# A change to a kernel

A Trainium2 kernel in Tile for eight cores. Each change is traced through the code before it is run; then its result is given, and at the end why.

## The inputs

From the reference program:

~~~python
kernel_name = 'mk_xattn_ffn_d1_seqx_r4_87dd29'
~~~

The reference program's inputs, by name, type and shape, before any split over the cores:

~~~text
x: bfloat16 [4, 512, 512]
ctx_1024: bfloat16 [4, 512, 256]
L0_xattn_in_proj_w: bfloat16 [512, 256]
L0_xattn_conv_w: bfloat16 [512, 4]
L0_xattn_conv_b: bfloat16 [512]
L0_xattn_x_proj_w: bfloat16 [48, 512]
L0_xattn_dt_proj_w: bfloat16 [512, 16]
L0_xattn_dt_proj_b: bfloat16 [512]
L0_xattn_A_log: bfloat16 [512, 16]
L0_xattn_D: bfloat16 [512]
L0_ffn_w_gate: bfloat16 [2048, 512]
L0_ffn_w_up: bfloat16 [2048, 512]
L0_ffn_w_down: bfloat16 [512, 2048]
L0_ffn_ln_weight: bfloat16 [2048]
~~~

## The kernel

This version passes the check below. Parts that the changes do not touch are left out, as marked.

~~~python
from contextlib import nullcontext
from concourse import bass, mybir
BF = mybir.dt.bfloat16
F16 = mybir.dt.float16
F32 = mybir.dt.float32
ACT = mybir.ActivationFunctionType
OP = mybir.AluOpType
AX = mybir.AxisListType
RND = 1536.0
FLOOR = 1e-5 * 1e-5 ** 0.5
GROUP = [list(range(8))]
CH = [(0, 256), (256, 128), (384, 128)]
BIAS = {
}
FORM = {
}
class Lazy:
    def __init__(self, tile, ops=()):
        self.tile, self.ops = tile, ops
    def __getitem__(self, key):
        return Lazy(self.tile, self.ops + (("__getitem__", (key,), {}),))
    def __getattr__(self, name):
        if name not in ("rearrange", "unsqueeze", "broadcast_to", "bitcast"):
            raise AttributeError(name)
        return lambda *a, **k: Lazy(self.tile, self.ops + ((name, a, k),))
    def on(self, buf):
        ap = self.tile.view(buf)
        for name, a, k in self.ops:
            ap = getattr(ap, name)(*a, **k)
        return ap
    def ap_now(self):
        return self.on(self.tile.buf)
class Logical:
    def __init__(self, pool, shape, dtype, sample):
        self.pool, self.shape, self.dtype, self.buf, self.sample = pool, shape, dtype, None, sample
        self.users = []
# ... lines 37 to 51 left out
    def __init__(self, eng):
        self.eng, self.calls, self.reads, self.writes = eng, [], [], []
        self.cost, self.lat, self.bias, self.pipe, self.cols = 0.0, 0.0, 0.0, 0.0, []
        self.preds, self.succs, self.tiles = {}, [], []
        self.start = self.end = None
    def gap(self, p):
        if p.eng == self.eng:
            return p.lat + (0.13 if self.preds[p] == 2 and p.eng in "VSG" else 0.0)
        return p.lat + 0.17
class PeClock:
    TICK, BUSY, BASE = 3.4133, 3060, 21.4
    def __init__(self):
        self.tick, self.count, self.streak = 0, 0.0, 0
    def rate(self):
        return 0.000833 if not self.streak else 0.000417 if self.streak == 1 else 0.000513
    def run(self, start, work):
        t = start + self.BASE
        for cols, weight in work:
# ... lines 70 to 87 left out
class Recorder:
    def __init__(self, sched, key, eng):
        self.sched, self.key, self.eng = sched, key, eng
    def __getattr__(self, name):
        fn = getattr(self.eng, name)
        return lambda *a, **k: self.sched.add(self.key, name, fn, a, k)
def elems(ap):
    n = 1
    for _, c in ap.ap[1:]:
        n *= c
    return n
class Scheduler:
    def __init__(self):
        self.ops, self.group, self.pools = [], None, {}
    def pool(self, name, bufs):
        self.pools[name] = bufs
    def tile(self, pool, shape, dtype):
        return Lazy(Logical(pool, list(shape), dtype, self.pools[pool][0]))
    def __enter__(self):
        self.group = Op(None)
        return self
    def __exit__(self, *a):
        op, self.group = self.group, None
        if a[0] is None and op.calls:
            self.ops.append(op)
    def region(self, x):
        if isinstance(x, Lazy):
            ap, name = x.on(x.tile.sample), id(x.tile)
        else:
            ap, name = x, x.name
        if "DRAM" in str(ap.space):
            return (name, 0, 1, [(0, 1)]) if name.startswith("Cd") else None
        size = 4 if ap.dtype == F32 else 2
        dims = list(ap.ap)
        step = dims[0][0]
        p0, f0 = divmod(ap.offset, step)
        starts, run = [f0], 1
        for s, c in sorted(dims[1:]):
            if s == 0 or c == 1:
                continue
            if s <= run or len(starts) * c > 64:
                run = max(run, s * (c - 1) + run)
            else:
                starts = [q + s * i for q in starts for i in range(c)]
        return (name, p0, p0 + dims[0][1], [(q * size, (q + run) * size) for q in starts])
    def add(self, key, name, fn, args, kw, cost=None, lat=0.0, writes=None):
        is_ap = lambda x: isinstance(x, (Lazy, bass.AP))
        outs = list(writes) if writes is not None else [x for x in (kw.get("out"), kw.get("accum_out")) if is_ap(x)]
        ins = [v for k, v in kw.items() if k not in ("out", "accum_out") and is_ap(v)]
        if writes is None:
            rest = list(args)
            if "out" not in kw and rest and is_ap(rest[0]):
                outs.append(rest.pop(0))
            ins += [v for v in rest if is_ap(v)]
        else:
            ins += [v for v in args if is_ap(v) and all(v is not w for w in outs)]
        op = self.group or Op(key)
        op.eng = key
        op.calls.append((fn, args, kw))
        op.reads += [r for r in map(self.region, ins) if r]
        op.writes += [r for r in map(self.region, outs) if r]
        if key == "S":
            f = kw.get("func")
            if name == "preload_act_table_set":
                op.writes.append(("table", 0, 1, [(0, 1)]))
            elif f in (ACT.Exp, ACT.Ln, ACT.Silu):
                op.reads.append(("table", 0, 1, [(0, 1)]))
        if key == "T":
            op.writes += [(("bank", id(x.tile)), 0, 1, [(0, 1)]) for x in outs]
        for x in ins + outs:
            if isinstance(x, Lazy) and x.tile not in op.tiles:
                op.tiles.append(x.tile)
        scalars = sum(map(is_ap, args[2:4])) + is_ap(kw.get("scalar"))
        op.cost += self.price(key, name, ins, outs, kw, scalars) if cost is None else cost
        if key == "T":
            o, w = self.plain(outs[0]), kw.get("lhsT", ins[0])
            op.cols.append((elems(o) * (1.0 if o.ap[0][1] > 64 else 0.51), elems(o) * self.plain(w).ap[0][1] / 128.0))
        if name == "dma_start" or name == "exchange":
            o = self.plain(outs[0])
            op.pipe = o.ap[0][1] * elems(o) * (4 if o.dtype == F32 else 2) / (340e3 if name == "dma_start" else 360e3)
            op.pre, op.post, op.least = (1.0, 0.9, 1.3) if name == "dma_start" else (0.35, 0.35, 1.6)
            lat = op.pre + max(op.pipe + op.post, op.least) - 0.4
        op.lat = max(op.lat, lat)
        if self.group is None:
            self.ops.append(op)
    def either(self, *forms):
        n = len(self.ops)
        forms[FORM.get(n, 0)]()
        assert len(self.ops) == n + 1
    def plain(self, x):
        return x.on(x.tile.sample) if isinstance(x, Lazy) else x
    def price(self, key, name, ins, outs, kw, scalars=0):
        if name == "preload_act_table_set":
            return 1.3
        if name == "dma_start":
            return 0.4 if key != "G" else 0.7
        aps = [self.plain(x) for x in ins + outs]
        n = max(elems(a) for a in aps)
        wide = any(a.dtype == F32 and elems(a) > 4 for a in aps)
        psum = any("PSUM" in str(a.space) for a in aps)
        ptr = sum(elems(a) == 1 for a in map(self.plain, ins)) if n > 4 else 0
        if key == "V" and n <= 4 and name in ("tensor_scalar", "scalar_tensor_tensor"):
            ptr = scalars
        if key == "T":
            o = self.plain(outs[0])
            return elems(o) * (0.00052 if o.ap[0][1] > 64 else 0.00027) + 0.01
        if key == "S":
            return 0.115 + n / 1400.0 + 0.09 * (ptr > 0) + 0.09 * ("accum_out" in kw)
        if key == "G":
            return {"memset": 0.45, "affine_select": 0.1 + n * 0.0009}.get(name, 0.5 if n <= 4 else 0.08 + n * 0.00195)
        if name == "tensor_tensor_scan":
            return 0.05 + n / 480.0
        per = 1.0
        if name in ("tensor_copy", "tensor_scalar", "memset"):
            per = (0.5 if not psum else 1.0) if wide else (0.25 if not psum else 0.5)
        elif name == "tensor_tensor" and not wide and not psum:
            per = 0.5
        return 0.067 + 0.06 * ptr + n * per / 960.0
    def link(self):
        seen = {}
        for op in self.ops:
            for acc, wr in [(r, False) for r in op.reads] + [(w, True) for w in op.writes]:
                for (prev, q, pw) in seen.get(acc[0], ()):
                    if prev is op or not (wr or pw) or acc[1] >= q[2] or q[1] >= acc[2]:
                        continue
                    if any(a < d and c < b for a, b in acc[3] for c, d in q[3]):
                        kind = 2 if pw and not wr else 1
                        op.preds[prev] = max(op.preds.get(prev, 0), kind)
            for acc, wr in [(r, False) for r in op.reads] + [(w, True) for w in op.writes]:
                seen.setdefault(acc[0], []).append((op, acc, wr))
            for t in op.tiles:
                t.users.append(op)
        for op in self.ops:
            for p in op.preds:
                p.succs.append(op)
    def run(self):
        self.link()
        for op in reversed(self.ops):
            op.rank = op.cost + max((q.gap(op) + q.rank for q in op.succs), default=op.lat)
        for i, op in enumerate(self.ops):
            op.index, op.bias = i, BIAS.get(i, 0)
        free = dict.fromkeys("VSGT", 0.0)
        free["P"] = 0.0
        bufs = {p: [[b, None] for b in bs] for p, bs in self.pools.items()}
        left = {op: len(op.preds) for op in self.ops}
        ready = [op for op in self.ops if not op.preds]
        order = []
        clock, pipe = PeClock(), 0.0
        while ready:
            best = {}
            for op in ready:
                est = max([free[op.eng]] + [p.end + op.gap(p) for p in op.preds])
                ok = True
                for t in op.tiles:
                    if t.buf is None:
                        when = [self.freed(b) for b in bufs[t.pool]]
                        when = [w for w in when if w is not None]
                        if not when:
                            ok = False
                            break
                        est = max(est, min(when))
                if ok:
                    best.setdefault(op.eng, []).append((est, op))
            if not best:
                raise RuntimeError("no buffer for any ready instruction: " + str([(o.eng, o.index) for o in ready][:9]))
            picks = []
            for eng, c in best.items():
                t = min(e for e, _ in c)
                picks.append(max(((o.rank + o.bias, -e, o.index, e, o) for e, o in c if e <= t + 0.15), key=lambda z: z[:3]))
            _, _, _, est, op = min(picks, key=lambda z: z[3])
            for t in op.tiles:
                if t.buf is None:
                    cand = [(self.freed(b), i) for i, b in enumerate(bufs[t.pool])]
                    w, i = max((c for c in cand if c[0] is not None and c[0] <= est + 1e-9))
                    bufs[t.pool][i][1] = t
                    t.buf = bufs[t.pool][i][0]
            op.start, op.end = est, est + op.cost
            if op.eng == "T":
                op.end = clock.run(est, op.cols)
            free[op.eng] = op.end
            if op.pipe:
                begin = max(est + op.pre, pipe)
                pipe = begin + op.pipe
                op.lat = max(pipe + op.post, begin + op.least) - op.end
            order.append(op)
            ready.remove(op)
# ... lines 274 to 284 left out
    def freed(self, b):
        t = b[1]
        if t is None:
            return 0.0
        if any(u.end is None for u in t.users):
            return None
        return max(u.end for u in t.users) + 0.12
def input_shard_spec():
    full = ("core_a", "core_b", "hbm")
    return {
        "ctx_1024": (("core_b", "hbm"), None, None),
        "L0_xattn_dt_proj_w": ("core_a", None),
        "L0_xattn_dt_proj_b": ("core_a",),
        "L0_xattn_A_log": ("core_a", None),
        "L0_xattn_D": ("core_a",),
        "L0_ffn_w_gate": (full, None),
        "L0_ffn_w_up": (full, None),
        "L0_ffn_w_down": (None, full),
    }
def kernel(tc, ins, outs):
# ... lines 305 to 313 left out
    V, S, G, T, SP = nc.vector, nc.scalar, nc.gpsimd, nc.tensor, nc.sync
    with tc.sbuf_pool(name="sb", bufs=1) as sb, \
# ... lines 316 to 319 left out
        sc = None
        def psum(shape, dtype=F32):
            if sc:
                return sc.tile("ps", shape, dtype)
            return ps.tile(shape, dtype, name="ps_t", tag="ps_t")
        def psum2(shape):
            if sc:
                return sc.tile("pd", shape, F32)
            return pd.tile(shape, F32, name="dB", tag="dB")
        def const(shape, dtype, name, tag=None):
            return sb.tile(shape, dtype, name=name, tag=tag or name)
# ... lines 331 to 338 left out
        cc = collective.__enter__()
        sems = iter(cc.sems)
        def exchange_now(dst, src, **pattern):
            sem = next(sems)
            inc = cc.remote_dma_broadcast_einops(dst, src, remote_sem=sem, **pattern)
            cc.wait_inc(sem, inc, acquire=[dst])
# ... lines 345 to 359 left out
        def load(eng, dst, src, off):
            eng.dma_start(out=dst, in_=src[bass.ds(off, 256), :].rearrange("(c p) d -> p c d", p=128))
# ... lines 362 to 388 left out
        def diag(dst, src, base=0):
            G.affine_select(out=dst, in_=src, pattern=[[-1, 128]], compare_op=OP.is_equal,
                            fill=0.0, base=base, channel_multiplier=1)
        diag(idb[:], ones[:])
        G.dma_start(out=dtw[:], in_=dtw_d[:, :].rearrange("(c p) r -> p c r", p=128))
        G.dma_start(out=dtT[32:33, :, :], in_=dtb_d[:].rearrange("(o c p) -> o c p", o=1, c=2))
# ... lines 395 to 401 left out
        G.dma_start(out=al[:], in_=al_d[:, :].rearrange("(c p) r -> p c r", p=128))
        G.dma_start(out=Dv[:], in_=D_d[:].rearrange("(c p) -> p c", p=128))
# ... lines 404 to 410 left out
        idf = const([128, 128], F32, "idf")
        diag(idf[:], onesf[:])
        G.affine_select(out=swp[:, 0:64], in_=onesf[:, 0:64], pattern=[[-1, 64]], compare_op=OP.is_equal,
                        fill=0.0, base=-64, channel_multiplier=1)
        G.affine_select(out=swp[:, 64:128], in_=onesf[:, 0:64], pattern=[[-1, 64]], compare_op=OP.is_equal,
                        fill=0.0, base=0, channel_multiplier=1)
        dD = const([128, 2, 128], BF, "dD")
        G.affine_select(out=dD[:], in_=Dv[:].unsqueeze(2).broadcast_to([128, 2, 128]),
                        pattern=[[0, 2], [-1, 128]], compare_op=OP.is_equal,
                        fill=0.0, base=0, channel_multiplier=1)
        G.tensor_copy(idh[:], idb[:])
        G.tensor_scalar(nid[:], idb[:], -1.0, None, OP.mult)
        pair = const([128, 128], F32, "pair")
        G.tensor_copy(pair[:], idb[:])
        G.tensor_tensor(out=pair[:], in0=pair[:], in1=swp[:], op=OP.add)
# ... lines 426 to 429 left out
        for c in range(2):
            V.memset(dA1[:, c, :, :, 0:1], 0.0)
        def filler(ap, n):
            for _ in range(n):
                T.matmul(ap, lhsT=warm[:, 0:128], rhs=warm[:, 0:elems(ap.on(ap.tile.sample) if sc else ap)], start=True, stop=True,
                         skip_group_check=True)
# ... lines 436 to 440 left out
        def transpose_pair(dst, src, base, evac):
            pt = psum([128, 2, 2, 128], BF)
            for dc in range(2):
                for k in range(2):
                    T.transpose(pt[:, dc, k, :], src[:, base + k, dc * 128:dc * 128 + 128], idb[:])
            evac(dst[:, :, base * 128:base * 128 + 256], pt[:].rearrange("p a b c -> p a (b c)"))
# ... lines 447 to 450 left out
        def in_proj(c0, et, fill=0):
            p1 = psum([128, 256])
            filler(p1[:], fill)
            for dc in range(2):
                T.matmul(p1[:], lhsT=wiT[:, dc, et * 128:et * 128 + 128],
                         rhs=ctxT[:, dc, c0:c0 + 256], start=dc == 0, stop=dc == 1)
            V.tensor_copy(xs[:, et, 4 + c0:260 + c0], p1[:])
        nconv = [0]
        def conv(c0, et, fill=0):
            nconv[0] += 1
            if nconv[0] % 3:
                p2 = psum2([128, 1, 256])[:, 0, :]
            else:
                p2 = (sc.tile("py", [128, 2, 256], F32) if sc else py.tile([128, 2, 256], F32, name="ypt"))[:, 0, :]
            with sc or nullcontext():
                filler(p2, fill)
                for j in range(4):
                    T.matmul(p2, lhsT=dcw[:, et * 4 + j, :],
                             rhs=xs[:, et, 1 + j + c0:257 + j + c0], start=j == 0, stop=j == 3)
            S.activation(out=u[:, et, c0:c0 + 256], in_=p2, func=ACT.Silu, bias=cbf[:, et:et + 1])
# ... lines 471 to 476 left out
        def z_silu(et):
            S.activation(out=sz[:, et, :], in_=zx[:, et, :], func=ACT.Silu, scale=zrs[:, et:et + 1],
                         bias=znb[:, et:et + 1])
# ... lines 480 to 496 left out
        pt = psum([128, 4, 48], BF)
# ... lines 498 to 506 left out
        conv(256, 1)
        pt = psum([16, 2, 128], BF)
        for et in range(2):
            T.transpose(pt[:, et, :], dtw[:, et, :], idb[:])
        V.tensor_copy(dtT[0:16, :, :], pt[:])
        for et in range(2):
            V.bn_aggr(out=zmv[:, et, :], in_=zst[:, et, :])
        BTq = const([128, 4, 16, 4], BF, "BTq")
        dgB = [const([128, 2, 16, 128], BF, f"dgB{i}", f"t_dgB{i}") for i in range(2)]
        Cd = nc.dram_tensor("Cd", [16, 512], BF)
        Cb = const([128, 16, 512], BF, "Cb")
        delta = const([128, 2, 512], BF, "delta")
        du = const([128, 2, 512], BF, "du")
        duT = const([128, 4, 256], BF, "duT")
        def x_proj(c0):
            p1 = psum([32, 256])
            with sc or nullcontext():
                for et in range(4):
                    T.matmul(p1[:], lhsT=xpT[:, et, 0:32], rhs=u[:, et, c0:c0 + 256], start=et == 0, stop=et == 3)
            copies(xd[0:32, c0:c0 + 256], p1[:], V)
            SP.dma_start(out=Cd[:, c0:c0 + 256], in_=xd[16:32, c0:c0 + 256])
            for g in range(4 if c0 == 0 else 2):
                n = 4 if c0 == 0 else 8
                SP.dma_start(out=Cb[:, g * n:g * n + n, c0:c0 + 256],
                             in_=Cd[g * n:g * n + n, c0:c0 + 256].unsqueeze(0).broadcast_to([128, n, 256]))
        def b_proj(c0):
            p2 = psum([128, 2, 16])
            with sc or nullcontext():
                for k in range(2):
                    lc = c0 // 128 + k
                    for et in range(4):
                        T.matmul(p2[:, k, :], lhsT=u[:, et, lc * 128:lc * 128 + 128], rhs=xpT[:, et, 32:48],
                                 start=et == 0, stop=et == 3)
            lc = c0 // 128
            V.tensor_copy(BTq[:, lc:lc + 2, :, :], p2[:].unsqueeze(3).broadcast_to([128, 2, 16, 4]))
        def diag_B_vector(lc):
            V.tensor_tensor(out=dgB[lc // 2][:, lc % 2, :, :].rearrange("p n (a b) -> p n a b", b=4),
                            in0=idb[:].rearrange("p (a b) -> p a b", b=4).unsqueeze(1).broadcast_to([128, 16, 32, 4]),
                            in1=BTq[:, lc, :, :].unsqueeze(2).broadcast_to([128, 16, 32, 4]), op=OP.mult)
        def diag_B_pool(lc):
            G.affine_select(out=dgB[lc // 2][:, lc % 2, :, :], in_=BTq[:, lc, :, 0:1].broadcast_to([128, 16, 128]),
                            pattern=[[0, 16], [-1, 128]], compare_op=OP.is_equal,
                            fill=0.0, base=0, channel_multiplier=1)
        def dt_matmul(c0, et):
            p3 = psum([128, 256])
            T.matmul(p3[:], lhsT=dtT[:, et, :], rhs=xd[:, c0:c0 + 256], start=True, stop=True)
            return p3
        sm = [const([128, 256], F32, f"sm{i}") for i in range(2)]
        def softplus(c0, et, p3):
            S.activation(out=sm[et][:], in_=p3[:], func=ACT.Exp)
            S.activation(out=sm[et][:], in_=sm[et][:], func=ACT.Ln, bias=1.0)
            V.scalar_tensor_tensor(out=delta[:, et, c0:c0 + 256], in0=sm[et][:], scalar=80.0,
                                   in1=p3[:], op0=OP.min, op1=OP.max)
            V.tensor_tensor(out=du[:, et, c0:c0 + 256], in0=delta[:, et, c0:c0 + 256],
                            in1=u[:, et, c0:c0 + 256], op=OP.mult)
        def du_transpose(c0, et):
            lc = c0 // 128
            p4 = psum([128, 2, 128], BF)
            with sc or nullcontext():
                for k in range(2):
                    T.transpose(p4[:, k, :], du[:, et, (lc + k) * 128:(lc + k) * 128 + 128], idb[:])
            copies(duT[:, lc:lc + 2, et * 128:et * 128 + 128], p4[:], V)
        wst = const([128, 3], F32, "wst")
        def w_abs(m):
            V.tensor_reduce(out=wst[:, m:m + 1], in_=wraw[:, m, :], axis=AX.X, op=OP.add, apply_absolute_value=True)
        region = Scheduler()
        region.pool("ps", [ps.tile([128, 512], F32, name="ps_t", tag="ps_t") for _ in range(3)])
        region.pool("pd", [pd.tile([128, 1024], F32, name="dB", tag="dB") for _ in range(2)])
        region.pool("py", [py.tile([128, 512], F32, name="ypt")])
        for name, n, size, dt in (("st", 3, 1024, BF), ("pr", 2, 1024, BF), ("xq", 2, 512, F16),
                                  ("xqT", 2, 512, BF), ("ot", 2, 512, BF)):
            region.pool(name, [const([128, size], dt, f"{name}{i}") for i in range(n)])
        sc = region
        V, S, G, T, SP = (Recorder(sc, k, e) for k, e in zip("VSGTP", (V, S, G, T, SP)))
        def both(call, *engines):
            sc.either(*(lambda e=e: call(e) for e in engines))
        def copies(out, in_, first):
            v, a = lambda: V.tensor_copy(out, in_), lambda: S.copy(out, in_)
            sc.either(*((v, a) if first is V else (a, v)))
        def exchange(dst, src, **pattern):
            sc.add("G", "exchange", exchange_now, (dst, src), pattern, cost=0.4, writes=[dst])
        x_proj(0)
        V.tensor_scalar(zve[:], zmv[:, :, 1], 1e-5, None, OP.add)
        G.tensor_tensor(out=zrs[:], in0=zve[:], in1=mhalf[:, 0:2], op=OP.pow)
        conv(256, 2)
        b_proj(0)
        diag_B_pool(1)
        p3 = dt_matmul(0, 0)
        conv(256, 3)
        for et in range(2):
            V.scalar_tensor_tensor(out=znb[:, et:et + 1], in0=zmv[:, et, 0:1], scalar=-1.0, in1=zrs[:, et:et + 1],
# ... lines 598 to 604 left out
        diag_B_pool(2)
        S.activation(out=Aneg[:], in_=al[:], func=ACT.Exp)
        w_abs(0)
        w_abs(1)
# ... lines 609 to 615 left out
        for ci, (c0, Lc) in enumerate(CH):
# ... lines 617 to 620 left out
            for b in range(4):
                SP.dma_start(out=t[b * nr:b * nr + nr, :],
                             in_=x[b, c0:c0 + Lc, :].rearrange("(l r) d -> l r d", r=8)[:, bass.ds(pid, 1), :])
            xr.append(t)
        lnf = zx[:].rearrange("p a b -> p (a b)")
        for h in range(2):
            SP.dma_start(out=lnf[h * 64:h * 64 + 64, :],
                         in_=lnw_d[h * 1024:h * 1024 + 1024].partition_broadcast(64))
        wmean = const([128, 3], F32, "wmean")
        wth = const([128, 2, 3], F32, "wth")
        wi_hl = const([128, 3072], BF, "wpos")
# ... lines 632 to 636 left out
        def w_stats():
            p1 = psum([128, 24])
            T.matmul(p1[:], lhsT=onesf[:], rhs=wsg[:].rearrange("p r f -> p (r f)"), start=True, stop=True)
            V.tensor_reduce(out=wmean[:], in_=p1[:].rearrange("p (r f) -> p f r", f=3), axis=AX.X, op=OP.add)
            V.tensor_scalar(wmean[:], wmean[:], 1.0 / 1048576.0, 1e-5, OP.mult, OP.max)
            V.tensor_scalar(wth[:, 0, :], wmean[:], 0.5, None, OP.mult)
            V.tensor_scalar(wth[:, 1, :], wmean[:], -0.5, None, OP.mult)
        def w_tern(m):
            V.tensor_scalar(wpos[:, m, :], wraw[:, m, :], wth[:, 0, m:m + 1], None, OP.is_gt)
            V.tensor_scalar(wneg[:, m, :], wraw[:, m, :], wth[:, 1, m:m + 1], None, OP.is_lt)
        def w_send(m, half):
            pw = psum([128, 4, 128])
            with sc or nullcontext():
                for q in range(4):
                    if m < 2:
                        c = (q % 2) * 512 + (half * 2 + q // 2) * 128
                    else:
                        c = q * 256 + half * 128
                    T.matmul(pw[:, q, :], lhsT=wpos[:, m, c:c + 128], rhs=idb[:], start=True, stop=False)
                    T.matmul(pw[:, q, :], lhsT=wneg[:, m, c:c + 128], rhs=nid[:], start=False, stop=True)
            dst = wsA[:, m, half * 512:half * 512 + 512] if m < 2 else wsB[:, half * 512:half * 512 + 512]
            copies(dst, pw[:].rearrange("p a b -> p (a b)"), S if half else V)
        def w_gather(m):
            if m == 1:
                exchange(wallA[:], wsA[:].rearrange("p a b -> p (a b)"), repeat="R p f -> S p R f")
            else:
                exchange(wallB[:], wsB[:], repeat="R p f -> S p R f")
# ... lines 664 to 670 left out
        def make_dB(i, fill=1):
# ... lines 672 to 675 left out
            def group(fill):
                with sc or nullcontext():
                    filler(t[:, 0:hn, :].rearrange("p a b -> p (a b)"), fill)
                    for k in range(2):
                        n0 = g * n + k * hn
                        bank = t[:, k * hn:k * hn + hn, :]
                        if c > 0:
                            T.matmul(bank[:, :, 0], lhsT=idb[:], rhs=carry[:, c - 1, et, n0:n0 + hn], start=True, stop=False,
                                     skip_group_check=True)
                        nl = Lc // 128
                        for l in range(nl):
                            L = c0 // 128 + l
                            T.matmul(bank[:, :, l * 128:l * 128 + 128], lhsT=duT[:, L, et * 128:et * 128 + 128],
                                     rhs=dgB[L // 2][:, L % 2, n0:n0 + hn, :], start=c == 0 and l == 0, stop=l == nl - 1,
                                     skip_group_check=True)
            sc.either(*(lambda f=f: group(f) for f in {1: (1, 0, 2), 2: (2, 1, 0), 0: (0, 1, 2)}[fill]))
        def make_dA0(i):
            c, et, g, n = steps[i]
            a = dA0[i % 3]
            for k in range(n):
                S.activation(out=a[:, k, 1:256], in_=delta[:, et, 1:256], func=ACT.Exp,
                             scale=Aneg[:, et, g * n + k:g * n + k + 1])
        def make_dA1(et, n0, n1):
            for k in range(n0, n1):
                S.activation(out=dA1[:, :, et, k, 1:128],
                             in_=delta[:, et, 256:512].rearrange("p (c l) -> p c l", c=2)[:, :, 1:128],
                             func=ACT.Exp, scale=Aneg[:, et, k:k + 1])
        def make_dAc():
            for c in range(2):
                l = 256 + 128 * c
                V.tensor_tensor(out=dAc[:, c, :, :], in0=Aneg[:],
                                in1=delta[:, :, l:l + 1].broadcast_to([128, 2, 16]), op=OP.mult)
            S.activation(out=dAc[:], in_=dAc[:], func=ACT.Exp)
        def scan(i):
            c, et, g, n = steps[i]
            Lc = CH[c][1]
            a = dA0[i % 3][:] if c == 0 else dA1[:, c - 1, et, g * n:g * n + n, :]
            s = st[i] = sc.tile("st", [128, n, Lc], BF)
            V.tensor_tensor_scan(out=s[:].rearrange("p a b -> p (a b)"),
                                 data0=a.rearrange("p a b -> p (a b)"),
                                 data1=dB[i][:].rearrange("p a b -> p (a b)"),
                                 initial=0.0, op0=OP.mult, op1=OP.add)
        def keep_last(i):
            c, et, g, n = steps[i]
            if c < 2:
                V.tensor_copy(last[:, c, et, g * n:g * n + n], st[i][:, :, CH[c][1] - 1])
        def make_carry(c, et):
            V.tensor_tensor(out=carry[:, c, et, :], in0=last[:, c, et, :], in1=dAc[:, c, et, :], op=OP.mult)
        def times_C(i, eng):
            c, et, g, n = steps[i]
            c0, Lc = CH[c]
            p = pr[i] = sc.tile("pr", [128, n, Lc], BF)
            both(lambda e: e.tensor_tensor(out=p[:], in0=st[i][:], in1=Cb[:, g * n:g * n + n, c0:c0 + Lc], op=OP.mult),
                 eng, V if eng is G else G)
        def reduce_n(i):
            c, et, g, n = steps[i]
            c0, Lc = CH[c]
            if g == 0 and et == 0:
                ypt[c] = sc.tile("py", [128, 2, 256], F32)
            y = ypt[c][:, et, 0:Lc]
            with sc or nullcontext():
                if g == 0:
                    T.matmul(y, lhsT=dD[:, et, :], rhs=u[:, et, c0:c0 + Lc], start=True, stop=False)
                last = (g + 1) * n == 16
                for k in range(n):
                    T.matmul(y, lhsT=idb[:], rhs=pr[i][:, k, :], start=False, stop=last and k == n - 1)
        def gate(c, et):
            c0, Lc = CH[c]
            V.tensor_tensor(out=yz[c][:, :, et, :], in0=ypt[c][:, et, 0:Lc].rearrange("p (l s) -> p s l", s=8),
                            in1=sz[:, et, c0:c0 + Lc].rearrange("p (l s) -> p s l", s=8), op=OP.mult)
        def send_y(c):
            exchange(yzr[c][:], yz[c][:], rearrange="R p S t l -> S p t R l")
        sqs = const([128, 512], BF, "sqs", "t_sm")
        def shift(out, in_, first):
            v = lambda: V.tensor_scalar(out, in_, -RND, None, OP.add)
            a = lambda: S.activation(out=out, in_=in_, func=ACT.Copy, bias=-RND)
            sc.either(*((v, a) if first is V else (a, v)))
        def affine(out, in_, scale, bias):
            sc.either(lambda: V.tensor_scalar(out, in_, scale, bias, OP.mult, OP.add),
                      lambda: S.activation(out=out, in_=in_, func=ACT.Identity, scale=scale, bias=bias))
        class Ffn:
            def __init__(self, c):
                self.c, self.nr = c, CH[c][1] // 8
                self.fold = self.nr == 16
                self.W = 1024 if self.fold else 2048
                f = str(c)
                self.s = const([128, 32], F32, "fs" + f)
                self.t = const([128, 12], F32, "ft" + f)
                if c == 0:
                    self.h = dcw[:].rearrange("p a b -> p (a b)")
                    self.hl = wi_hl
                    self.hq = wn_hq[:].bitcast(F16)
                    self.hqT = xs[:].rearrange("p a b -> p (a b)").rearrange("p (q l) -> p q l", q=16)
                elif c == 1:
                    self.h = const([128, 1024], BF, "h1", "t_h1")
                    self.hl = const([128, 1024], BF, "hl1", "t_hl1")
                    self.hq = const([128, 1024], F16, "hq1", "t_hq1")
                    self.hqT = const([128, 8, 128], BF, "hqT1", "t_hqT1")
                else:
                    hh = wsA
                    self.h, self.hl = hh[:, 0, :], hh[:, 1, :]
                    self.hq = wsB[:].bitcast(F16)
                    self.hqT = u[:, 0:2, :].rearrange("p a b -> p (a b)").rearrange("p (q l) -> p q l", q=8)
                self.x1 = x1s[:, c, :]
                self.ln = lnf if self.fold else lnw
            def k(self, a, b=None):
                return self.s[:, a:a + 1 if b is None else b]
            def x_rows(self, two):
# ... lines 784 to 787 left out
                else:
                    self.px = [psum([128, 512])[:]]
                M = 4 * nr
                with sc or nullcontext():
                    for p in self.px:
                        for d in range(2 if self.fold else 1):
                            o = p[d * M:d * M + M, :]
                            T.matmul(o, lhsT=idb[:, :M], rhs=xr[c][:], start=True, stop=False, skip_group_check=True)
                            for h in range(2):
                                for t in range(2):
                                    e0 = (h * 2 + t) * 128
                                    T.matmul(o[:, e0:e0 + 128],
                                             lhsT=yzr[c][:, t, 4 * h:4 * h + 4, :].rearrange("p b l -> p (b l)"),
                                             rhs=idb[:], start=False, stop=h == 1 and t == 1, skip_group_check=True)
                S.activation(out=self.x1, in_=self.px[-1], func=ACT.Identity, accum_out=self.t[:, 0:1])
            def x_max(self):
                k = self.k
                V.tensor_reduce(out=k(1), in_=self.px[0], axis=AX.X, op=OP.max)
                V.tensor_reduce(out=k(2), in_=self.px[0], axis=AX.X, op=OP.min)
            def x_quant(self):
                k, x1 = self.k, self.x1
                V.tensor_scalar(k(3), self.t[:, 0:1], -1.0 / 512.0, None, OP.mult)
                V.scalar_tensor_tensor(out=k(5), in0=k(2), scalar=-1.0, in1=k(3), op0=OP.mult, op1=OP.subtract)
                V.scalar_tensor_tensor(out=k(6), in0=k(1), scalar=k(3), in1=k(5), op0=OP.add, op1=OP.max)
                V.tensor_scalar(k(7), k(6), FLOOR, 1.0 / 127.0, OP.max, OP.mult)
                V.reciprocal(k(8), k(7))
                V.tensor_scalar(k(9), k(3), k(8), RND, OP.mult, OP.add)
                self.xq = sc.tile("xq", [128, 512], F16)
                affine(self.xq[:], x1, k(8), k(9))
                sq = sqs
                S.activation(out=sq[:], in_=x1, func=ACT.Square, bias=k(3), accum_out=self.t[:, 1:2])
            def x_trans(self, evac):
                pt = psum([128, 4, 128], F16)
                with sc or nullcontext():
                    for q in range(4):
                        T.transpose(pt[:, q, :], self.xq[:, q * 128:q * 128 + 128], idh[:])
                    self.xqT = sc.tile("xqT", [128, 4, 128], BF)
                shift(self.xqT[:], pt[:], evac)
            def x_scale(self):
                k = self.k
                V.tensor_scalar(k(11), self.t[:, 1:2], 1.0 / 512.0, 1e-5, OP.mult, OP.add)
                G.tensor_tensor(out=k(12), in0=k(11), in1=mhalf[:, 0:1], op=OP.pow)
            def x_scale2(self):
                k = self.k
                V.tensor_scalar(k(13, 15), wmean[:, 0:2], k(7), k(12), OP.mult, OP.mult)
                V.tensor_scalar(k(15), k(14), k(14), 1e6, OP.mult, OP.mult)
                V.reciprocal(k(16), k(15))
            def gate_up(self, j, both, tile):
                for m in both:
                    sc.either(*(lambda f=f: self.gate_up_group(j, m, tile[m], f) for f in (0, 2, 4)))
            def gate_up_group(self, j, m, o, fill):
                    with sc or nullcontext():
                        filler(o, fill)
                        for q in range(4):
                            sl = slice(m * 1024 + q * 256, m * 1024 + q * 256 + 256)
                            if self.fold:
                                for d in range(2):
                                    r = d * 4 + 2 * j
                                    T.matmul(o[d * 64:d * 64 + 64, :], lhsT=self.xqT[:, q, d * 64:d * 64 + 64],
                                             rhs=wallA[:, r:r + 2, sl], start=q == 0, stop=q == 3)
                            else:
                                T.matmul(o, lhsT=self.xqT[:, q, :], rhs=wallA[:, 2 * j:2 * j + 2, sl],
                                         start=q == 0, stop=q == 3)
            def glu_act(self, j, tile, evac):
                sl = slice(j * 512, j * 512 + 512)
                S.activation(out=self.hl[:, sl], in_=tile[0], func=ACT.Silu, scale=self.k(13))
                if evac:
                    copies(self.h[:, sl], tile[1], S)
                self.up = self.h[:, sl] if evac else tile[1]
            def glu_mul(self, j, up):
                sl = slice(j * 512, j * 512 + 512)
                mult = lambda e: e.tensor_tensor(out=self.h[:, sl], in0=up, in1=self.hl[:, sl], op=OP.mult)
                if isinstance(up, Lazy):
                    mult(V)
                else:
                    both(mult, V, G)
                sq = sqs
                S.activation(out=sq[:], in_=self.h[:, sl], func=ACT.Square, accum_out=self.t[:, 4 + j:5 + j])
                both(lambda e: e.tensor_tensor(out=self.hl[:, sl], in0=self.h[:, sl], in1=self.ln[:, sl], op=OP.mult), V, G)
            def glu_max(self, j):
                k = self.k
                sl = slice(j * 512, j * 512 + 512)
                V.tensor_reduce(out=k(17), in_=self.hl[:, sl], axis=AX.X, op=OP.max, apply_absolute_value=True)
                if j == 0:
                    V.tensor_scalar(k(21), k(17), 1.0 / 127.0, None, OP.mult)
                else:
                    V.scalar_tensor_tensor(out=k(21 + j), in0=k(17), scalar=1.0 / 127.0, in1=k(20 + j),
                                           op0=OP.mult, op1=OP.max)
            def h_stats(self):
                k = self.k
                nj = self.W // 512
                pt = psum([128, 2])
                with sc or nullcontext():
                    for j in range(nj):
                        T.matmul(pt[:, 0:1], lhsT=pair[:] if self.fold else idf[:], rhs=self.t[:, 4 + j:5 + j],
                                 start=j == 0, stop=j == nj - 1)
                V.tensor_scalar(k(27), pt[:, 0:1], 1.0 / 2048.0, k(16), OP.mult, OP.add)
                G.tensor_tensor(out=self.t[:, 8:9], in0=k(27), in1=phalf[:, 0:1], op=OP.pow)
                G.tensor_tensor(out=self.t[:, 9:10], in0=k(27), in1=mhalf[:, 0:1], op=OP.pow)
            def h_scale(self):
                k = self.k
                nj = self.W // 512
                m = k(20 + nj)
                if self.fold:
                    pt = psum([128, 2])
                    T.matmul(pt[:, 0:1], lhsT=swp[:], rhs=m, start=True, stop=True)
                    V.tensor_tensor(out=k(25), in0=m, in1=pt[:, 0:1], op=OP.max)
                    m = k(25)
                V.scalar_tensor_tensor(out=k(26), in0=self.t[:, 8:9], scalar=1e-5 / 127.0, in1=m,
                                       op0=OP.mult, op1=OP.max)
                V.reciprocal(k(28), k(26))
            def h_quant(self):
                k = self.k
                n = self.W // 2
                for p in range(2):
                    V.tensor_scalar(self.hq[:, p * n:p * n + n], self.hl[:, p * n:p * n + n], k(28), RND, OP.mult, OP.add)
                V.tensor_scalar(k(30), k(26), wmean[:, 2:3], self.t[:, 9:10], OP.mult, OP.mult)
            def h_trans(self, q4, evac):
                pt = psum([128, 4, 128], F16)
                with sc or nullcontext():
                    for q in range(4):
                        c = (q4 * 4 + q) * 128
                        T.transpose(pt[:, q, :], self.hq[:, c:c + 128], idh[:])
                o = self.hqT[:, q4 * 4:q4 * 4 + 4, 0:128]
                shift(o, pt[:], evac)
            def down(self, part=None):
                if self.fold:
                    po = self.po = psum([128, 256])
                    for q0 in range(0, 16, 8):
                        with sc:
                            for q in range(q0, q0 + 8):
                                d, kk = (q % 2), q // 2
                                r = d * 8 + kk
                                for ch in range(2):
                                    c0 = (r % 2) * 512 + ch * 256
                                    T.matmul(po[ch * 64:ch * 64 + 64, :], lhsT=self.hqT[:, kk, d * 64:d * 64 + 64],
                                             rhs=wallB[:, r // 2, c0:c0 + 256], start=q == 0, stop=q == 15,
                                             skip_group_check=True)
                else:
                    if part != 1:
                        self.po = sc.tile("py", [128, 512], F32)
                    for r0 in range(8 * (part or 0), 16 if part is None else 8 * part + 8, 4):
                        with sc:
                            for r in range(r0, r0 + 4):
                                T.matmul(self.po[:], lhsT=self.hqT[:, r, 0:128],
                                         rhs=wallB[:, r // 2, (r % 2) * 512:(r % 2) * 512 + 512],
                                         start=r == 0, stop=r == 15, skip_group_check=True)
            def finish(self):
                k, c, nr = self.k, self.c, self.nr
                c0, Lc = CH[c]
                if self.fold:
                    ot = sc.tile("ot", [128, 512], BF)[64 * c - 64:64 * c, :]
                    for d in range(2):
                        sl = slice(d * 64, d * 64 + 64)
                        V.scalar_tensor_tensor(out=ot[:, d * 256:d * 256 + 256], in0=self.po[sl, :],
                                               scalar=self.s[sl, 30:31],
                                               in1=self.x1[sl, d * 256:d * 256 + 256], op0=OP.mult, op1=OP.add)
                else:
                    ot = sc.tile("ot", [128, 512], BF)
                    ot = ot[:]
                    V.scalar_tensor_tensor(out=ot, in0=self.po[:], scalar=k(30), in1=self.x1,
                                           op0=OP.mult, op1=OP.add)
                exchange(gat[c].rearrange("p (r f) -> p r f", r=8), ot, repeat="R p f -> S p R f")
                for b in range(4):
                    (S if c == 2 and b % 2 else SP).dma_start(
                        out=out[b, c0:c0 + Lc, :].rearrange("(l r) d -> l (r d)", r=8),
                        in_=gat[c][b * nr:b * nr + nr, :])
        F = [None] * 3
        x1s = None
        def body(i, pool=True, fill=1):
            if i + 1 < len(steps) and i + 1 not in dB:
                make_dB(i + 1, fill)
            scan(i)
            if i > 0:
                keep_last(i - 1)
            times_C(i, G if pool else V)
            if i > 0:
                reduce_n(i - 1)
# ... lines 966 to 1027 left out
        def gu_pe(f, j, pool=False):
            if pool:
                t = psum2([128, 2, 512])
                t0 = [t[:, 0, :], t[:, 1, :]]
            else:
                t0 = [psum([128, 512])[:] for _ in range(2)]
            F[f].gate_up(j, (0, 1), t0)
            return t0
        def gu_act(f, j, t0, evac):
            F[f].glu_act(j, t0, evac)
            return F[f].up
        def gu(f, j, evac, pool=False):
            return gu_act(f, j, gu_pe(f, j, pool), evac)
# ... lines 1041 to 1119 left out
~~~

## The check

Each version is built for the chip and then run in the instruction-level simulator with its race detector on. The run must end, and the outputs must be finite and agree with the reference within bounds. A version can fail by a data race, a semaphore race, a deadlock, NaN or inf, wrong values, a read of memory that it has not written, or a refusal by the build. The simulator fills memory that was never written with NaN and refuses most reads of bytes that still belong to an earlier tile. Tile gives a tile its slot at its first write; tiles of one tag take their slots in the order in which the code first writes them, while other ready work may be reordered; a deadlock over slots is found when the kernel is built. The race detector takes semaphore waits and drains, with what follows from them, as order. Queue order serves between TensorE's matmuls and transposes, except in the row-tile case below; on another engine it does not order a compute instruction's write after an earlier compute instruction's read, whatever the distance. It also counts as data races, when nothing orders them, two engines on one PSUM bank and 32-partition quadrant, reads included; two matmuls from different row tiles of one tiling mode into one bank and quadrant; and two Pool instructions in which different Q7 cores both read or both write the same 16 partitions, the cores being counted from each operand's start partition. A wait on an engine's compute instruction covers its earlier compute instructions. Most reads of SBUF or PSUM bytes last written under another tensor's name are refused, padding included.

## Change 1, to the kernel above

~~~diff
--- before.py
+++ after.py
@@ -161,11 +161,14 @@
         op.cost += self.price(key, name, ins, outs, kw, scalars) if cost is None else cost
         if key == "T":
             o, w = self.plain(outs[0]), kw.get("lhsT", ins[0])
-            op.cols.append((elems(o) * (1.0 if o.ap[0][1] > 64 else 0.51), elems(o) * self.plain(w).ap[0][1] / 128.0))
+            w = self.plain(w)
+            slow = 480 if w.dtype == F32 and name == "matmul" else 0
+            op.cols.append((slow + elems(o) * (1.0 if o.ap[0][1] > 64 else 0.51), elems(o) * w.ap[0][1] / 128.0))
+            op.cost += slow * 0.00052
         if name == "dma_start" or name == "exchange":
             o = self.plain(outs[0])
             op.pipe = o.ap[0][1] * elems(o) * (4 if o.dtype == F32 else 2) / (340e3 if name == "dma_start" else 360e3)
-            op.pre, op.post, op.least = (1.0, 0.9, 1.3) if name == "dma_start" else (0.35, 0.35, 1.6)
+            op.pre, op.post, op.least = (1.0, 0.9, 1.3) if name == "dma_start" else (0.35, 0.35, 2.2)
             lat = op.pre + max(op.pipe + op.post, op.least) - 0.4
         op.lat = max(op.lat, lat)
         if self.group is None:
@@ -185,6 +188,7 @@
         n = max(elems(a) for a in aps)
         wide = any(a.dtype == F32 and elems(a) > 4 for a in aps)
         psum = any("PSUM" in str(a.space) for a in aps)
+        is_ap, f = (lambda x: isinstance(x, (Lazy, bass.AP))), kw.get("func")
         ptr = sum(elems(a) == 1 for a in map(self.plain, ins)) if n > 4 else 0
         if key == "V" and n <= 4 and name in ("tensor_scalar", "scalar_tensor_tensor"):
             ptr = scalars
@@ -192,9 +196,11 @@
             o = self.plain(outs[0])
             return elems(o) * (0.00052 if o.ap[0][1] > 64 else 0.00027) + 0.01
         if key == "S":
-            return 0.115 + n / 1400.0 + 0.09 * (ptr > 0) + 0.09 * ("accum_out" in kw)
+            ptr = is_ap(kw.get("scale")) + is_ap(kw.get("bias")) + (f == ACT.Ln) * 0.5
+            inner = "PSUM" not in str(self.plain(ins[0]).space)
+            return 0.04 + n * 0.00086 + 0.09 * ptr + 0.09 * ("accum_out" in kw) + 0.045 * inner
         if key == "G":
-            return {"memset": 0.45, "affine_select": 0.1 + n * 0.0009}.get(name, 0.5 if n <= 4 else 0.08 + n * 0.00195)
+            return {"memset": 0.45, "affine_select": 0.1 + n * 0.0009}.get(name, 0.51 if n <= 4 else 0.15 + n * 0.001875)
         if name == "tensor_tensor_scan":
             return 0.05 + n / 480.0
         per = 1.0
@@ -576,6 +582,7 @@
         for name, n, size, dt in (("st", 3, 1024, BF), ("pr", 2, 1024, BF), ("xq", 2, 512, F16),
                                   ("xqT", 2, 512, BF), ("ot", 2, 512, BF)):
             region.pool(name, [const([128, size], dt, f"{name}{i}") for i in range(n)])
+        region.pools["ot"].append(du[:, 0, :])
         sc = region
         V, S, G, T, SP = (Recorder(sc, k, e) for k, e in zip("VSGTP", (V, S, G, T, SP)))
         def both(call, *engines):
@@ -746,6 +753,7 @@
         def send_y(c):
             exchange(yzr[c][:], yz[c][:], rearrange="R p S t l -> S p t R l")
         sqs = const([128, 512], BF, "sqs", "t_sm")
+        gm = delta
         def shift(out, in_, first):
             v = lambda: V.tensor_scalar(out, in_, -RND, None, OP.add)
             a = lambda: S.activation(out=out, in_=in_, func=ACT.Copy, bias=-RND)
@@ -806,12 +814,12 @@
                 V.tensor_reduce(out=k(2), in_=self.px[0], axis=AX.X, op=OP.min)
             def x_quant(self):
                 k, x1 = self.k, self.x1
-                V.tensor_scalar(k(3), self.t[:, 0:1], -1.0 / 512.0, None, OP.mult)
+                both(lambda e: e.tensor_scalar(k(3), self.t[:, 0:1], -1.0 / 512.0, None, OP.mult), V, G)
                 V.scalar_tensor_tensor(out=k(5), in0=k(2), scalar=-1.0, in1=k(3), op0=OP.mult, op1=OP.subtract)
                 V.scalar_tensor_tensor(out=k(6), in0=k(1), scalar=k(3), in1=k(5), op0=OP.add, op1=OP.max)
-                V.tensor_scalar(k(7), k(6), FLOOR, 1.0 / 127.0, OP.max, OP.mult)
+                both(lambda e: e.tensor_scalar(k(7), k(6), FLOOR, 1.0 / 127.0, OP.max, OP.mult), V, G)
                 V.reciprocal(k(8), k(7))
-                V.tensor_scalar(k(9), k(3), k(8), RND, OP.mult, OP.add)
+                both(lambda e: e.tensor_scalar(k(9), k(3), k(8), RND, OP.mult, OP.add), V, G)
                 self.xq = sc.tile("xq", [128, 512], F16)
                 affine(self.xq[:], x1, k(8), k(9))
                 sq = sqs
@@ -825,12 +833,12 @@
                 shift(self.xqT[:], pt[:], evac)
             def x_scale(self):
                 k = self.k
-                V.tensor_scalar(k(11), self.t[:, 1:2], 1.0 / 512.0, 1e-5, OP.mult, OP.add)
+                both(lambda e: e.tensor_scalar(k(11), self.t[:, 1:2], 1.0 / 512.0, 1e-5, OP.mult, OP.add), V, G)
                 G.tensor_tensor(out=k(12), in0=k(11), in1=mhalf[:, 0:1], op=OP.pow)
             def x_scale2(self):
                 k = self.k
-                V.tensor_scalar(k(13, 15), wmean[:, 0:2], k(7), k(12), OP.mult, OP.mult)
-                V.tensor_scalar(k(15), k(14), k(14), 1e6, OP.mult, OP.mult)
+                both(lambda e: e.tensor_scalar(k(13, 15), wmean[:, 0:2], k(7), k(12), OP.mult, OP.mult), V, G)
+                both(lambda e: e.tensor_scalar(k(15), k(14), k(14), 1e6, OP.mult, OP.mult), V, G)
                 V.reciprocal(k(16), k(15))
             def gate_up(self, j, both, tile):
                 for m in both:
@@ -867,6 +875,17 @@
             def glu_max(self, j):
                 k = self.k
                 sl = slice(j * 512, j * 512 + 512)
+                if not self.fold:
+                    if j % 2:
+                        G.tensor_tensor(out=gm[:, j // 2, :], in0=self.hl[:, sl], in1=self.hl[:, sl.start - 512:sl.start],
+                                        op=OP.abs_max)
+                        V.tensor_reduce(out=k(17), in_=gm[:, j // 2, :], axis=AX.X, op=OP.max)
+                    if j == 1:
+                        V.tensor_scalar(k(21), k(17), 1.0 / 127.0, None, OP.mult)
+                    if j == 3:
+                        V.scalar_tensor_tensor(out=k(24), in0=k(17), scalar=1.0 / 127.0, in1=k(21),
+                                               op0=OP.mult, op1=OP.max)
+                    return
                 V.tensor_reduce(out=k(17), in_=self.hl[:, sl], axis=AX.X, op=OP.max, apply_absolute_value=True)
                 if j == 0:
                     V.tensor_scalar(k(21), k(17), 1.0 / 127.0, None, OP.mult)
@@ -876,12 +895,13 @@
             def h_stats(self):
                 k = self.k
                 nj = self.W // 512
-                pt = psum([128, 2])
-                with sc or nullcontext():
-                    for j in range(nj):
-                        T.matmul(pt[:, 0:1], lhsT=pair[:] if self.fold else idf[:], rhs=self.t[:, 4 + j:5 + j],
-                                 start=j == 0, stop=j == nj - 1)
-                V.tensor_scalar(k(27), pt[:, 0:1], 1.0 / 2048.0, k(16), OP.mult, OP.add)
+                if self.fold:
+                    pt = psum([128, 2])
+                    T.matmul(pt[:], lhsT=pair[:], rhs=self.t[:, 4:6], start=True, stop=True)
+                    V.tensor_reduce(out=k(27), in_=pt[:], axis=AX.X, op=OP.add)
+                else:
+                    V.tensor_reduce(out=k(27), in_=self.t[:, 4:4 + nj], axis=AX.X, op=OP.add)
+                both(lambda e: e.tensor_scalar(k(27), k(27), 1.0 / 2048.0, k(16), OP.mult, OP.add), V, G)
                 G.tensor_tensor(out=self.t[:, 8:9], in0=k(27), in1=phalf[:, 0:1], op=OP.pow)
                 G.tensor_tensor(out=self.t[:, 9:10], in0=k(27), in1=mhalf[:, 0:1], op=OP.pow)
             def h_scale(self):
@@ -901,7 +921,7 @@
                 n = self.W // 2
                 for p in range(2):
                     V.tensor_scalar(self.hq[:, p * n:p * n + n], self.hl[:, p * n:p * n + n], k(28), RND, OP.mult, OP.add)
-                V.tensor_scalar(k(30), k(26), wmean[:, 2:3], self.t[:, 9:10], OP.mult, OP.mult)
+                both(lambda e: e.tensor_scalar(k(30), k(26), wmean[:, 2:3], self.t[:, 9:10], OP.mult, OP.mult), V, G)
             def h_trans(self, q4, evac):
                 pt = psum([128, 4, 128], F16)
                 with sc or nullcontext():
~~~

### Trace

1. The diff, hunk by hunk.
- `add`: a float32 matmul gets `slow = 480` in `op.cols` and `op.cost`; the exchange `least` goes from 1.6 to 2.2. These are schedule estimates.
- `price`: `is_ap, f` defined; new S formula; G constants altered.
- `region.pools["ot"].append(du[:, 0, :])`: a third buffer for pool "ot", 128 x 512 BF inside `du`.
- `gm = delta`: an alias of [128, 2, 512] BF.
- `x_quant`, `x_scale`, `x_scale2`, `h_quant`: small `V.tensor_scalar` calls go through `both(..., V, G)`.
- `glu_max`: for the non-folded chunk, pairs of 512 columns are joined on G by `abs_max` into `gm`, then reduced on V.
- `h_stats`: folded, one matmul of [128, 2] plus a reduce; otherwise a reduce of `t[:, 4:8]` with no matmul. Then k(27) is updated in place.

2. Can the new `add` lines raise? `w = kw.get("lhsT", ins[0])` is passed through `self.plain`, which turns a Lazy into an AP; `.dtype` is already used on such APs in `region`. A transpose has no lhsT, takes its input, and gets slow 0 because its name is not "matmul". `op.cols` remains a pair, the form that `run` unpacks with `for cols, weight in work`. No fault arises here.

3. Can the new S price raise? It reads `ins[0]`. For `S.activation` the keyword `in_` comes before any scale or bias; for `S.copy(out, in_)` the first argument is popped as output and `in_` remains. `preload_act_table_set` and `dma_start` return earlier. `is_ap` covers both Lazy and AP, and a float bias counts 0. Closed.

4. Do altered costs break an order? They change only the choice among ready instructions. `link` still sets predecessors from regions, and Tile generates the waits for the emitted order. A different order could meet `raise RuntimeError("no buffer for any ready instruction...` over the three "ps", two "pd" or one "py" buffers. Part of `run` is left out and the times cannot be computed here, so this remains a residue.

5. `both` calls `sc.either`, which runs `forms[FORM.get(n, 0)]()`. `FORM` is printed empty, so form 0, V, runs. Each lambda records one call, so `len(self.ops) == n + 1` holds. Apart from that of k(27), the V instructions are the earlier ones. If G were chosen, the operands would be [128, 1] or [128, 2] float32 in SBUF, with no PSUM operand; k(27) in particular was first moved out of PSUM.

6. The "ot" buffer: first allocation. `cand` holds (0.0, 0), (0.0, 1), (0.0, 2) and `max` takes index 2, so the first `finish` writes `du[:, 0, :]`. Shape: row of 512 BF, step 1024 elements. `sample` stays `pools["ot"][0]`, an ordinary tile. `view` is among the left-out lines, and whether it accepts an AP in place of a tile cannot be read.

7. Could `ot` overwrite `du` too early? `region` names a Lazy by `id(x.tile)` and `du` by `x.name`, so `link` draws no edge between them. `du` is written in `softplus` and read in `du_transpose`; its values go to `duT`, and `reduce_n` uses `u`, not `du`. The first `finish` needs chunk 0 scanned, gated, exchanged and passed through a whole FFN. For chunk 0 the transposes are true ancestors. For columns 256 to 511 the chain does not force it: only the chunk 1 and 2 steps depend on those transposes. Their rank carries a long path of scans, an exchange and an FFN, and that and the vector work likely put them far ahead in time. Once emitted in that order, Tile sees both accesses in the tile `du` and waits for the transpose before the write. The schedule, rather than an edge, carries this one.

8. Does the exchange read only written bytes of that buffer? For c = 0, `ot[:]` has all 128 partitions written by one instruction. For c = 1 the slice is partitions 0 to 63, for c = 2 partitions 64 to 127; each has two writes of 256 columns, together 512. Bytes are written under `du` and read under `du`. That closes it.

9. `gm = delta`: who reads `delta` after? `softplus`, `make_dA0`, `make_dA1` and `make_dAc` read it. Here both names give `x.name`, so `link` records write-after-read in recording order. The danger would be `glu_max` of chunk 0 recorded before a `make_dA1`. The call sites are left out. `make_dA1(et, ...)` fills both later chunks at once, and every chunk 1 scan needs it, whereas `glu_max` on chunk 0 follows an exchange, `x_rows`, quantisation and `gate_up`. The likely recording order is safe, not proven.

10. `glu_max` by hand, c = 0. j = 0: returns, nothing. j = 1: G reads `hl[:, 512:1024]` and `hl[:, 0:512]`, writes `gm[:, 0, :]`; V reduces to k(17), k(21) = k(17)/127. j = 2: nothing. j = 3: columns 1536:2048 and 1024:1536 into `gm[:, 1, :]`; k(24) = max(k(17)/127, k(21)). `h_scale` reads `k(20 + nj)` = k(24) with nj = 4. Values agree: abs_max leaves nonnegative BF numbers, exact, so the plain max is right.

11. Is the G instruction legal? All three operands lie in SBUF, start at partition 0, and each Q7 core keeps its own 16 partitions. Its readers sit on V, a cross-engine dependency that Tile covers. Whether Pool takes `abs_max` the Trainium skill does not say; Pool already runs `pow` and `mult` through this call.

12. `h_stats`. Folded: nj = 2, `t[:, 4:6]` is written by the two Square accumulators; `pair` is identity plus half swap, so row p gets p and p±64 for each column, and the reduce adds both: the former sum. One start/stop matmul of 2 columns fills pt fully. Per the Trainium skill's PSUM page, V may read PSUM at any dtype. Otherwise `t[:, 4:8]` holds four written columns; the old identity matmul only added them. k(27) is float32, and the in-place update is an ordinary V read-after-write that Tile waits on. The removed matmul takes its PSUM tile with it, and no other line uses that tile.

13. Weighing: arithmetic, column indices and written ranges agree throughout. The riskiest access is `ot` in `du`, closed by the long chain of step 7 rather than by an edge; next come `gm` in `delta`, closed by `link` given the likely call order, and a changed schedule that runs out of buffers. None is certain, so a pass is expected.

Verdict before the run: it passes the check (chance of passing: 74 in 100).

### Result

The version was refused by the build.

~~~text
AssertionError: tensor_tensor on nc.gpsimd: abs_max with in0 dt.bfloat16, in1 dt.bfloat16 and out dt.bfloat16 has no Pool-engine datapath: with a floating-point out the Pool engine runs only pow, or add, subtract and mult on floating-point inputs (neuron-cc: NCC_IBIR766 "the Pool engine only supports pow/add/subtract/mult for float TensorTensor", or NCC_IXCG966 / NCC_IXCG083 when in0 is a 32- or 64-bit integer); use nc.vector.tensor_tensor
~~~

## Trying a fix

The build refuses a `tensor_tensor` on `nc.gpsimd` whose operation is `abs_max` and whose in0, in1 and out are all bfloat16. With a floating-point out, a `tensor_tensor` on Pool runs only `pow`, `add`, `subtract` and `mult`. The one such call is the line that change 1 adds in `glu_max` of the non-folded chunk, `G.tensor_tensor(out=gm[:, j // 2, :], ...)` with `op=OP.abs_max`: `gm` is `delta`, a BF tile, and `self.hl` is `wi_hl`, also BF. Step 11 left exactly this point open. One repair is to supply the pairwise maximum of absolute values on an engine that has it. The vector engine, named by the message, keeps the pairing, `gm` and the plain `OP.max` reduce. The other printed `G.tensor_tensor` calls use `pow` or `add`, and those behind `both` use `mult`, so none repeats the slip.

~~~diff
--- before.py
+++ after.py
@@ -878,5 +878,5 @@
                 if not self.fold:
                     if j % 2:
-                        G.tensor_tensor(out=gm[:, j // 2, :], in0=self.hl[:, sl], in1=self.hl[:, sl.start - 512:sl.start],
+                        V.tensor_tensor(out=gm[:, j // 2, :], in0=self.hl[:, sl], in1=self.hl[:, sl.start - 512:sl.start],
                                         op=OP.abs_max)
                         V.tensor_reduce(out=k(17), in_=gm[:, j // 2, :], axis=AX.X, op=OP.max)
~~~

The join then runs on V over the same [128, 512] SBUF operands, both starting at partition 0, so the Pool restriction no longer applies and the values stay the same. `link` still orders it after the writes of `hl` and the reads of `delta`. The recorded count of operations is unchanged. The refusal may have hidden a fault in the `ot` buffer inside `du`, whose `view` is not printed, or a shortage of buffers under the new order; both look unlikely. Chance of passing: 77 in 100.

The patched version stopped with an error in the simulator.

~~~text
concourse.bass_interp.WorkerFailure: Worker process crashed during simulation: 1 (exit code 1), 2 (exit code 1), 3 (exit code 1), 4 (exit code 1), 5 (exit code 1), 6 (exit code 1), 8 (exit code 1)
Worker 1 raised NotImplementedError: DVE TensorTensor wait:S[DVE_88]>=132 out=[dt.bfloat16@delta_329_set:[[1024, 128], [1, 512]]] in=[dt.bfloat16@wpos_358_set+512:[[3072, 128], [1, 512]], dt.bfloat16@wpos_358_set:[[3072, 128], [1, 512]]] op=AluOpType.abs_max  update:S[DVE_88]++1 layer=timed_kernel: abs_max has no VectorE implementation on trn2 (neuron-cc rejects it); use GpSimd
(The other workers' errors are in this exception's `raised`, and on stderr.)
~~~

### A second try, on top of the first

The first try removed the Pool refusal, but its patch fell short: the cause named the wrong engine's limit only, and `abs_max` as a two-tensor operation fails on V as well. Worker 1's message is the DVE TensorTensor of `glu_max` for chunk 0 at j = 1: out is `delta` (`gm`), and the inputs are the `wpos` storage of `wi_hl` at +512 and at +0, 512 columns each. Neither engine can run it. The pair maximum can instead come from an operation that the kernel already runs: `V.tensor_reduce` with `op=OP.max` and `apply_absolute_value=True`, as in the folded branch. Over `self.hl[:, sl.start - 512:sl.stop]` it takes both 512-column halves at once, columns 0 to 1023 at j = 1 and 1024 to 2047 at j = 3. `gm` then has no use and goes. No other printed line names `abs_max`.

~~~diff
--- before.py
+++ after.py
@@ -754,5 +754,4 @@
             exchange(yzr[c][:], yz[c][:], rearrange="R p S t l -> S p t R l")
         sqs = const([128, 512], BF, "sqs", "t_sm")
-        gm = delta
         def shift(out, in_, first):
             v = lambda: V.tensor_scalar(out, in_, -RND, None, OP.add)
@@ -878,7 +877,6 @@
                 if not self.fold:
                     if j % 2:
-                        V.tensor_tensor(out=gm[:, j // 2, :], in0=self.hl[:, sl], in1=self.hl[:, sl.start - 512:sl.start],
-                                        op=OP.abs_max)
-                        V.tensor_reduce(out=k(17), in_=gm[:, j // 2, :], axis=AX.X, op=OP.max)
+                        V.tensor_reduce(out=k(17), in_=self.hl[:, sl.start - 512:sl.stop], axis=AX.X, op=OP.max,
+                                        apply_absolute_value=True)
                     if j == 1:
                         V.tensor_scalar(k(21), k(17), 1.0 / 127.0, None, OP.mult)
~~~

The reduce form already runs in the passing kernel, and the maximum over 1024 columns equals the maximum of the two halves, so k(21), k(24) and `h_scale` get the same values. The writes into `delta` disappear, and with them that aliasing risk. One recorded operation fewer per pair shifts later indices, which is harmless with the printed empty `FORM` and `BIAS`. What remains is the changed order against the buffer pools and the `ot` buffer in `du`; the build of the first try passed those allocations. Chance of passing: 86 in 100.

The patched version passed the check.

The run confirms that one `V.tensor_reduce` over each 1024 columns supplies the maxima in the simulator; the patched version was not run on a chip. It cures the fault, and gives up Pool's share of the maximum and the use of `delta` as a buffer. Reducing each 512 columns on V, as the folded branch does, would also serve. The first try's "an engine that has it" is false of V. The second's "the wrong engine's limit" is false too: Pool's limit was real. The `ot` buffer was not tested alone.

## Why change 1 failed

The rule comes from the first message: with a floating-point output a `tensor_tensor` on the Pool engine runs only `pow`, or add, subtract and mult on floating-point inputs. The call was a bare `G.` call, not inside `both`. Before the change these maxima were kept safe by `V.tensor_reduce` with `apply_absolute_value=True`, which takes the absolute value inside the reduce.

The second rule comes from the first try's run: VectorE on trn2 has no implementation of `abs_max` as a `tensor_tensor`. That message's advice to use GpSimd does not help here, because the build refuses the bfloat16 form on Pool. The pairwise `abs_max` had to go on either engine, and here its destination `gm` went with it.

On a chip. The build refuses this version, so no program exists and nothing reaches a chip.

The trace in hindsight. Step 11 went wrong. It left open whether Pool takes `abs_max`, and leaned on the fact that `pow` and `mult` already run there. Acceptance of two operators was carried over to a third unchecked. The printed code gave a warning: the passing kernel's `G.tensor_tensor` and V-or-G `tensor_tensor` calls use only `OP.pow`, `OP.add` and `OP.mult`, while absolute maxima stay on V through `apply_absolute_value=True`. So `OP.abs_max` in a `tensor_tensor` was a new operator among the printed calls.

Step 13 then left this question out of its ranking and put `ot` in `du` and `gm` in `delta` first. The patched version keeps the `ot` buffer and passes, so with the order emitted there that suspicion did not come true. It drops `gm`; the first try kept it but stopped at its first use, so its ordering against `delta` was never settled. Step 10's column ranges and its path to `k(21)` and `k(24)` hold, and the patched version keeps them.

To carry over. When a change brings in a `tensor_tensor` operator that the kernel has not used, compare it and its dtypes with what the engine accepts. On Pool, with a floating-point output, that is, per the message here, only pow, or add, subtract and mult on floating-point inputs. Other operators seen working on that engine do not vouch for a new one, and a message that names another engine does not show that this engine has the operator: `abs_max` failed on V as well. A form that the kernel already runs is the safer repair.
